# A change to a kernel

A Trainium2 kernel in raw Bass. Each change is traced through the code before it is run; then its result is given, and at the end why.

## The inputs

From the reference program:

~~~python
kernel_name = 'mk_metaformer_d2_conv_nhwc512_r4_8b817d'
~~~

The reference program's inputs, by name, type and shape:

~~~text
x: float32 [16, 16, 16, 128]
L0_conv_kernel: float32 [3, 3, 16, 128]
L0_conv_bias: float32 [128]
L0_ffn_W_router: float32 [128, 32]
L0_ffn_b_router: float32 [32]
L0_ffn_W_up: float32 [8, 128, 341]
L0_ffn_b_up: float32 [8, 341]
L0_ffn_W_down: float32 [32, 341, 128]
L0_ffn_b_down: float32 [32, 128]
L1_conv_qkv_w: float32 [384, 128]
L1_conv_qkv_b: float32 [384]
L1_conv_bias_table: float32 [225, 16]
L1_ffn_gate_w: float32 [8, 128]
L1_ffn_w1: float32 [8, 384, 128]
L1_ffn_w3: float32 [8, 384, 128]
L1_ffn_w2: float32 [8, 128, 384]
~~~

## The kernel

This version passes the check below. Parts that the changes do not touch are left out, as marked.

~~~python
from contextlib import ExitStack, contextmanager
import concourse.bass as bass
from concourse import mybir
F32 = mybir.dt.float32
F16 = mybir.dt.float16
I32 = mybir.dt.int32
BF16 = mybir.dt.bfloat16
ALU = mybir.AluOpType
ACT = mybir.ActivationFunctionType
AX = mybir.AxisListType
P = 128
IMAGES, SIDE = 16, 16
TOKENS = IMAGES * SIDE * SIDE
TILES = TOKENS // P
BLOCKS = TILES // 4
PAD = SIDE + 2
TAPS = 9
EXPERTS_B, GROUPS_B = 32, 8
CAP = TOKENS // EXPERTS_B
FF_B = 341
CHUNKS_B = [(0, 128), (128, 128), (256, FF_B - 256)]
DOWN_B = [P, P, FF_B - 2 * P + 1]
ROW_B = P + EXPERTS_B
HEADS, HDIM, WIN = 16, 8, 64
SCALE = HDIM ** -0.5
CHUNKS_C = 4
EXPERTS_D, FF_D = 8, 384
CHUNKS_D = FF_D // P
PAIRS = 2 * TOKENS
WORD_D = 8
EARLY_D = 6
TILES_D = PAIRS // P + EXPERTS_D
RUN_D = TILES_D - 1
ROWS_D = 6
OUT_D = 6
X_AHEAD = 4
ID_SHIFT = 2048
RANK_DIGITS, DIGIT_BITS = 3, 10
STRIDES = [4 ** k for k in reversed(range(DIGIT_BITS // 2))]
SEG = TOKENS // 4
def constants():
# ... lines 42 to 65 left out
    parts["slot_hi"] = np.broadcast_to(np.tile(np.repeat(np.arange(8), 16), 2), (P, 8 * EXPERTS_B))
    parts["slot_lo"] = np.broadcast_to(np.repeat(np.arange(16), EXPERTS_B), (P, 16 * EXPERTS_B))
    def candidates(stride):
        return np.array([0, stride, 2 * stride, 0.5 - 3 * stride])
# ... lines 70 to 80 left out
def window_mask():
    import numpy as np
    region = np.zeros((SIDE, SIDE))
    cuts = (slice(0, -8), slice(-8, -4), slice(-4, None))
    for a, hs in enumerate(cuts):
        for b, ws in enumerate(cuts):
            region[hs, ws] = 3 * a + b
    win = region.reshape(2, 8, 2, 8).transpose(0, 2, 1, 3).reshape(2, 2, WIN)
    return (-100.0 * (win[:, :, :, None] != win[:, :, None, :])).astype(np.float32).reshape(2, P, WIN)
class Tally:
    def __init__(self):
        self.base, self.steps, self.i, self.per = 0, 0, None, 0
    def next(self):
        self.steps += 1
        return self.now()
    def now(self):
        if self.i is None:
            return self.base + self.steps
        return self.i * self.per + (self.base + self.steps)
    @contextmanager
    def loop(self, eng, rounds, per):
        self.base, self.steps = self.base + self.steps, 0
        with eng.Fori(0, rounds) as i:
            self.i, self.per = i, per
            yield i
            assert self.steps == per, (self.steps, per)
        self.base, self.steps, self.i = self.base + rounds * per, 0, None
def short_pipeline(n, parts):
    for k in range(n + max(lag for _, lag in parts)):
        for fn, lag in parts:
            if 0 <= k - lag < n:
                fn(k - lag)
def metaformer(nc, const_at, x, conv_w, conv_b, w_router, router_bias, w_up, up_bias, w_down,
               qkv_w, qk_bias, v_bias, rel_bias, mask, gate_w, w1, w3, w2, const, out):
    with ExitStack() as ctx:
        def sb(name, shape, dt=F32):
            return ctx.enter_context(nc.sbuf_tensor(name, shape, dt))
        def sem(name):
            return ctx.enter_context(nc.semaphore(name))
        def dram(name, shape, dt=F32):
            return nc.dram_tensor(name, shape, dt, kind="Internal").ap()
        psum = ctx.enter_context(nc.psum_tensor("psum", [P, 8, 512], F32))
# ... lines 123 to 132 left out
        def C(name):
            a, b = const_at[name]
            return cst[:, a:b]
# ... lines 136 to 160 left out
        xn = sb("xn", [P, 2, 4, P])
        xt = sb("xt", [P, 2, 512])
        conv_sb = sb("conv_sb", [P, TAPS, P])
        conv_bs = sb("conv_bs", [P, 1])
# ... lines 165 to 180 left out
        gw = sb("gw", [P, EXPERTS_D])
        w13_sb = sb("w13_sb", [P, EXPERTS_D, 2, FF_D])
        w2_sb = sb("w2_sb", [P, EXPERTS_D, CHUNKS_D, P])
        TE = [P, TILES, EXPERTS_D]
        lg = sb("lg", TE)
# ... lines 186 to 196 left out
        weight1, weight2 = weights[:, 0, :], weights[:, 1, :]
        weights_i = sb("weights_i", [P, 2, TILES])
        n_tile = sb("n_tile", [P, EXPERTS_D, TILES])
        n_run = sb("n_run", [P, EXPERTS_D, TILES])
# ... lines 201 to 212 left out
        PT = [P, 2 * TILES]
# ... lines 214 to 229 left out
        yx_d, at = shared(arena, at, [P, OUT_D, 2, P])
        w2_t, at = shared(arena, at, [P, 4, CHUNKS_D, P])
        w13_t, _ = shared(arena_b, 0, [P, 3, 2, FF_D])
        back1 = extra
        back2 = scratch[:, 0:TILES * P].rearrange("p (t c) -> p t c", c=P)
# ... lines 235 to 285 left out
        dve_seq = sem("dve_seq")
        dve_n = Tally()
        s_zero = sem("s_zero")
        s_pad = sem("s_pad")
        a_sqrt, b_sqrt, c_sqrt, d_sqrt = (sem(f"{s}_sqrt") for s in "abcd")
        a_var, b_var, c_var, d_var = (sem(f"{s}_var") for s in "abcd")
        a_xn = sem("a_xn")
        a_tr = sem("a_tr")
        a_pad = sem("a_pad")
        a_conv = sem("a_conv")
        a_relu = sem("a_relu")
        a_back = sem("a_back")
        a_res = sem("a_res")
        b_xn, b_tr, b_xt, b_logit = (sem(f"b_{s}") for s in ("xn", "tr", "xt", "logit"))
        b_tab = sem("b_tab")
        b_sub, b_exp, b_gate, b_gtab, b_gtr = (sem(f"b_{s}") for s in ("sub", "exp", "gate", "gtab", "gtr"))
        b_cnt, b_sum, b_tot, b_off, b_pos, b_ptr = (sem(f"b_{s}") for s in ("cnt", "sum", "tot", "off", "pos", "ptr"))
        b_oh, b_ohmm, b_ids, b_idt, b_idx, b_int, b_key, b_digit, b_cand, b_sign, b_won, b_higher, b_nsum = (
            sem(f"b_{s}") for s in ("oh", "ohmm", "ids", "idt", "idx", "int", "key", "digit", "cand", "sign", "won",
                                    "higher", "nsum"))
        b_xg, b_xgt, b_up, b_act, b_down, b_y = (
            sem(f"b_{s}") for s in ("xg", "xgt", "up", "act", "down", "y"))
        b_w = [sem(f"b_w{i}") for i in range(2)]
        b_gath = [sem(f"b_gath{i}") for i in range(4)]
        b_sc = [sem(f"b_sc{i}") for i in range(2)]
        b_init = sem("b_init")
        b_one = sem("b_one")
        b_ohhi, b_ohid = sem("b_ohhi"), sem("b_ohid")
        done = sem("done")
        c_ld = [sem(f"c_ld{i}") for i in range(4)]
        (c_sum, c_rel, c_one, c_xn, c_tr, c_xt, c_qkv, c_q, c_k, c_v, c_s, c_sb, c_mx, c_sub, c_exp, c_pt,
         c_pe, c_av, c_o, c_res, c_va, c_vb, c_qb, c_rs) = (sem(f"c_{s}") for s in (
             "sum", "rel", "one", "xn", "tr", "xt", "qkv", "q", "k", "v", "s", "sb", "mx", "sub", "exp",
             "pt", "pe", "av", "o", "res", "va", "vb", "qb", "rs"))
        (d_xn, d_tr, d_xt, d_log, d_dm, d_ex, d_sel, d_pre, d_map, d_oh, d_ohp, d_oht, d_inv, d_idx) = (
            sem(f"d_{s}") for s in ("xn", "tr", "xt", "log", "dm", "ex", "sel", "pre", "map", "oh", "ohp", "oht",
                                    "inv", "idx"))
        d_tab = sem("d_tab")
        d_lane = sem("d_lane")
        d_wt, d_wi, d_ximg, d_xback = (sem(f"d_{n}") for n in ("wt", "wi", "ximg", "xback"))
        c_st = sem("c_st")
        f_scaled = sem("f_scaled")
        e_tr, e_xt, e_h1, e_h3, e_silu, e_act, e_yp, e_y, e_w, e_w2 = (
            sem(f"e_{s}") for s in ("tr", "xt", "h1", "h3", "silu", "act", "yp", "y", "w", "w2"))
        e_ld = [sem(f"e_ld{i}") for i in range(ROWS_D)]
        e_st = [sem(f"e_st{i}") for i in range(OUT_D)]
        f_back = [sem(f"f_back{i}") for i in range(BLOCKS)]
        f_sum = sem("f_sum")
        x_v = x.rearrange("(t p) c -> p t c", p=P)
        out_v = out.rearrange("(t p) c -> p t c", p=P)
        block = ctx.enter_context(nc.Block())
        CONV_LOADS = [(conv_sb[:], conv_w.rearrange("p (t c) -> p t c", t=TAPS)), (conv_bs[:], conv_b)]
        LOADS = [(cst[:, P:], const[:, P:]), (wr_sb[:], w_router), (br_sb[:], router_bias.partition_broadcast(P)),
                 (bu_sb[:], up_bias),
                 (wqkv[:], qkv_w), (qkb[:], qk_bias), (vb_sb[:], v_bias.partition_broadcast(P)), (rel[:, 0, :], rel_bias),
                 (rel[:, 1, :], rel_bias), (msk[:], mask.rearrange("h p j -> p h j")), (gw[:], gate_w),
                 (w13_sb[:, :, 0, :], w1), (w13_sb[:, :, 1, :], w3), (w2_sb[:], w2)]
        def reload(queue, src, dst):
            src_v = src.rearrange("(t p) c -> p t c", p=P)
            for c in range(4):
                queue.dma_start(dst[:, 8 * c:8 * c + 8], src_v[:, 8 * c:8 * c + 8]).then_inc(c_ld[c], 16)
        def tile_experts(engine):
            words = nc.values_load_multi_w_load_instructions(packed_i[0:1, :], engines=(engine,),
                                                             min_val=0, max_val=8 ** WORD_D - 1)[1]
            return lambda t: (words[t // WORD_D] >> (3 * (t % WORD_D))) & 7
        @block.sync
        def _(sp):
            for c in range(4):
                sp.dma_start(x_tok[:, 8 * c:8 * c + 8, :], x_v[:, 8 * c:8 * c + 8, :]).then_inc(ld_x[c], 16)
            for dst, src in LOADS:
                sp.dma_start(dst, src).then_inc(ld_w, 16)
            sp.wait_ge(s_zero, 1)
            for c in range(4):
                sp.dma_start(y_odd.rearrange("(p line) c -> p (line c)", p=P)[:, 1024 * c:1024 * (c + 1)],
                             zeros[:]).then_inc(b_init, 16)
            tab_v = table.rearrange("(t p) c -> p t c", p=P)
            for n in range(BLOCKS):
                sp.wait_ge(b_xn, n + 1)
                sp.dma_start(tab_v[:, 4 * n:4 * n + 4, 0:P], xn[:, 1]).then_inc(b_tab, 16)
            sp.wait_ge(a_res, BLOCKS)
            y_windows = y_even.rearrange("(t win line col) k -> line win col t k", win=2, line=8, col=8)
            for r in range(8):
                for w in range(2):
                    at = 16 * r + 8 * w
                    sp.dma_start(y_windows[r, w], x_tok[at:at + 8]).then_inc(b_init, 16)
            sp.wait_ge(b_gate, 1)
# ... lines 372 to 396 left out
            for b in range(OUT_D):
                sp.wait_ge(e_st[b], 16 * len(range(b, RUN_D, OUT_D)))
            for n in range(BLOCKS):
                for k, dst in enumerate((back1, back2)):
# ... lines 401 to 407 left out
        def _(pool):
# ... lines 409 to 415 left out
            def fetch(e):
                nc.gpsimd.indirect_dma_start(
                    out=rows_b[:, e // 4 % 4, e % 4, :], out_offset=None, in_=table[:, :],
                    in_offset=bass.IndirectOffsetOnAxis(ap=idx[:, e:e + 1], axis=0),
                    bounds_check=last_row, oob_is_err=True,
                ).then_inc(b_gath[e // 4 % 4], 16)
            def add_rows(e):
                pool.wait_ge(b_y, e // 4 + 1)
                if e > 1:
                    pool.wait_ge(b_sc[e % 2], 16 * (e // 2))
                nc.gpsimd.indirect_dma_start(
                    out=(y_even, y_odd)[e % 2][:, :],
                    out_offset=bass.IndirectOffsetOnAxis(ap=idx_w[:, e:e + 1], axis=0),
                    in_=y_b[:, e // 4 % 2, e % 4, :], in_offset=None, bounds_check=last_row,
                    oob_is_err=True, compute_op=ALU.add,
                ).then_inc(b_sc[e % 2], 16)
            LAG = 3
# ... lines 433 to 445 left out
            def value_bias(t):
                pool.wait_ge(c_xn, t + 1)
                xs = x_tok[:, t:t + 1, :]
                nc.gpsimd.tensor_tensor(xs, xs, vb_sb[:].unsqueeze(1), ALU.add).then_inc(c_vb, 1)
            def values(t):
                pool.wait_ge(c_va, t + 1)
                if t > 1:
                    pool.wait_ge(c_av, t - 1)
                nc.gpsimd.tensor_tensor(
                    v_x[:, t % 2, :, :, :, 0:HDIM].rearrange("p w a h d -> p (w a) h d"),
                    extra[:, t:t + 1, :].rearrange("p o (a d) -> p (o a) d", d=HDIM).unsqueeze(2)
                    .to_broadcast([P, 16, 2, HDIM]),
                    C("half").unsqueeze(1).unsqueeze(3).to_broadcast([P, 16, 2, HDIM]), ALU.mult).then_inc(c_v, 1)
            def minus_peak(t):
                pool.wait_ge(c_mx, t + 1)
                v = score[:, t % 2, :].rearrange("p (h j) -> p h j", j=WIN)
                nc.gpsimd.tensor_tensor(v, v, peak[:, t % 2, :].unsqueeze(2).to_broadcast([P, HEADS, WIN]),
                                        ALU.subtract).then_inc(c_sub, 1)
            def residual(t):
                pool.wait_ge(c_o, t + 1)
                pool.wait_ge(c_vb, t + 1)
                xs = x_tok[:, t:t + 1, :]
                nc.gpsimd.tensor_tensor(xs, xs, att[:, t % 2:t % 2 + 1, :], ALU.add).then_inc(c_res, 1)
# ... lines 469 to 479 left out
            def gather(t):
                if ROWS_D <= t < ROWS_D + X_AHEAD:
                    pool.wait_ge(e_tr, t - ROWS_D + 1)
                if t >= ROWS_D + X_AHEAD:
                    pool.wait_ge(e_yp, t - ROWS_D - X_AHEAD + 1)
                nc.gpsimd.indirect_dma_start(
                    out=rows_d[:, t % ROWS_D, :], out_offset=None, in_=normed[:, :],
                    in_offset=bass.IndirectOffsetOnAxis(ap=gather_i[:, t:t + 1], axis=0),
                    bounds_check=last_token, oob_is_err=True).then_inc(e_ld[t % ROWS_D], 16)
            def scatter(t):
                pool.wait_ge(e_y, t + 1)
                nc.gpsimd.indirect_dma_start(
                    out=results[:, :],
                    out_offset=bass.IndirectOffsetOnAxis(ap=dest_i[:, t:t + 1], axis=0),
                    in_=yx_d[:, t % OUT_D, 0, :], in_offset=None, bounds_check=last_result,
                    oob_is_err=True).then_inc(e_st[t % OUT_D], 16)
            AHEAD = 6
            for t in range(AHEAD):
                gather(t)
            pool.wait_ge(d_idx, 2)
            for t in range(RUN_D):
                if t + AHEAD < RUN_D:
                    gather(t + AHEAD)
                if t > 0:
                    scatter(t - 1)
            scatter(RUN_D - 1)
        @block.vector
        def _(dve):
            def stats_of(tiles):
                for t in range(tiles.start, tiles.stop):
                    ins = nc.vector.bn_stats(stats[:, t, :], x_tok[:, t, :])
                ins.then_inc(dve_seq, 1)
                dve.wait_ge(dve_seq, dve_n.next())
# ... lines 513 to 526 left out
            def inverse_root(tiles, sqrt_done, n):
                dve.wait_ge(sqrt_done, n)
                nc.vector.reciprocal(rstd[:, tiles], std[:, tiles]).then_inc(dve_seq, 1)
                dve.wait_ge(dve_seq, dve_n.next())
            def norm(dst, t):
                return nc.vector.tensor_scalar(dst, x_tok[:, bass.ds(t, 1), :], mean[:, bass.ds(t, 1)],
                                               rstd[:, bass.ds(t, 1)], ALU.subtract, ALU.mult)
            def block_variance(n, var_ready, eps):
                tiles = slice(4 * n, 4 * n + 4)
                stats_of(tiles)
                variance(tiles, var_ready, eps)
            def block_norm(n, slot, sqrt_done, ready):
                inverse_root(slice(4 * n, 4 * n + 4), sqrt_done, n + 1)
                for k in range(4):
                    ins = norm(xn[:, slot, k, :], 4 * n + k)
                ins.then_inc(ready, 1)
            def variance_a(n):
                if n % 2 == 0:
                    dve.wait_ge(ld_x[n // 2], 16)
                block_variance(n, a_var, 1e-6)
            def norm_a(n):
                if n > 0:
                    dve.wait_ge(a_tr, n)
                block_norm(n, 0, a_sqrt, a_xn)
            def residual(n):
                dve.wait_ge(a_back, n + 1)
                dve.wait_ge(a_xn, n + 1)
                xs = x_tok[:, 4 * n:4 * n + 4, :]
                nc.vector.tensor_tensor(xs, psum[:, 4 + n % 2, :].rearrange("p (t c) -> p t c", c=P), xs,
                                        ALU.add).then_inc(a_res, 1)
            def variance_b(n):
                dve.wait_ge(a_res, n + 1)
                block_variance(n, b_var, 1e-5)
            def norm_b(n):
                if n > 0:
                    dve.wait_ge(b_tr, n)
                    dve.wait_ge(b_tab, 16 * n)
                block_norm(n, 1, b_sqrt, b_xn)
# ... lines 565 to 592 left out
            def banks(row):
                return row.rearrange("p (a n) -> p a n", a=2)
# ... lines 595 to 601 left out
            def rank_rounds(d):
# ... lines 603 to 618 left out
                dve.wait_ge(b_cand, len(STRIDES) * (d + 1) + d + 1)
                nc.vector.tensor_scalar(thr_digit[:, bass.ds(d, 1)], cand[:, 0:1], -1.0, None,
                                        ALU.add).then_inc(dve_seq, 1)
                dve_n.next()
# ... lines 623 to 625 left out
            with dve_n.loop(dve, RANK_DIGITS - 1, len(STRIDES) + 3) as d:
# ... lines 627 to 630 left out
                dve.wait_ge(b_digit, RANK_DIGITS)
                nc.vector.scalar_tensor_tensor(key[:], key[:], cand[:, 0:1], digit16[:, bass.ds(d + 1, 1)],
                                               ALU.is_equal, ALU.mult).then_inc(dve_seq, 1)
                dve_n.next()
# ... lines 635 to 681 left out
            with dve.Fori(0, TILES // 4) as i:
                for k in range(4):
                    u, b = 4 * i + k, k
                    dve.wait_ge(b_ohmm, u + 1)
                    nc.vector.tensor_tensor(oh_hi[:, b], hi16[:, bass.ds(u, 1), :].rearrange("p o (h e) -> p (o h) e", h=2)
                                            .unsqueeze(2).to_broadcast([P, 2, 8, 16]),
                                            slot_hi[:], ALU.is_equal).then_inc(b_ohhi, 1)
                    nc.vector.tensor_tensor(oh_lo[:, b], lo16[:, bass.ds(u, 1), :].to_broadcast([P, 16, EXPERTS_B]),
                                            slot_lo[:], ALU.is_equal).then_inc(b_oh, 1)
            dve.wait_ge(b_ohmm, 4 + TILES)
# ... lines 692 to 713 left out
            def group_rows(g):
                dve.wait_ge(b_xg, g + 1)
                if g > 1:
                    dve.wait_ge(b_up, 3 * g - 3)
                nc.vector.tensor_copy(xt[:, g % 2, :], psum[:, g % 2, :]).then_inc(b_xgt, 1)
            group_rows(0)
            for g in range(GROUPS_B):
# ... lines 721 to 731 left out
            def heads(ap):
                return ap.rearrange("p (h j) -> p h j", j=WIN)
# ... lines 734 to 740 left out
            def chunk(c):
                return slice(8 * c, 8 * c + 8)
            def chunk_variance(c):
                dve.wait_ge(c_sum, c + 1)
                stats_of(chunk(c))
                variance(chunk(c), c_var, 1e-6)
            def chunk_scale(c):
                inverse_root(chunk(c), c_sqrt, c + 1)
                nc.vector.scalar_tensor_tensor(recentre[:, chunk(c)], mean[:, chunk(c)], -1.0, rstd[:, chunk(c)],
                                               ALU.mult, ALU.mult).then_inc(c_rs, 1)
            def later_chunks(t):
                if 2 < t <= CHUNKS_C + 1:
                    chunk_scale(t - 2)
                if 0 < t < CHUNKS_C:
                    chunk_variance(t)
# ... lines 756 to 760 left out
            def keys(t):
                b = t % 2
                dve.wait_ge(c_q, t + 1)
                dve.wait_ge(c_va, t + 1)
                if t > 1:
                    dve.wait_ge(c_s, t - 1)
                nc.vector.scalar_tensor_tensor(
                    k_x[:, b], psum[:, 1, P:2 * P].unsqueeze(1).to_broadcast([P, 4, P]), qkb[:, 1:2],
                    C("head_of_4").unsqueeze(2).to_broadcast([P, 4, P]),
                    ALU.add, ALU.mult).then_inc(c_k, 1)
            def add_bias(t):
                b = t % 2
                dve.wait_ge(c_s, t + 1)
                if t > 1:
                    dve.wait_ge(c_exp, t - 1)
                nc.vector.tensor_tensor(score[:, b, :].rearrange("p (q n) -> p q n", q=4),
                                        psum[:, 2:6, 0:4 * WIN],
                                        rel[:, b, :].rearrange("p (q n) -> p q n", q=4), ALU.add).then_inc(c_sb, 1)
            def find_peak(t):
                b = t % 2
                dve.wait_ge(c_sb, t + 1)
                nc.vector.tensor_reduce(peak[:, b, :], heads(score[:, b, :]), AX.X, ALU.max).then_inc(c_mx, 1)
            def normalize(t):
                b = t % 2
                dve.wait_ge(c_av, t + 1)
                if t > 1:
                    dve.wait_ge(c_res, t - 1)
                o = psum[:, 0, P:P + HEADS * (HDIM + 1)].rearrange("p (h d) -> p h d", d=HDIM + 1)
                nc.vector.reciprocal(inv_sum[:, b, :], o[:, :, HDIM]).then_inc(c_one, 1)
                dve.wait_ge(c_one, 2 + t + 1)
                nc.vector.tensor_tensor(att[:, b, :].rearrange("p (h d) -> p h d", d=HDIM), o[:, :, 0:HDIM],
                                        inv_sum[:, b, :].unsqueeze(2).to_broadcast([P, HEADS, HDIM]),
                                        ALU.mult).then_inc(c_o, 1)
            def tile_stats(t):
                dve.wait_ge(c_res, t + 1)
                nc.vector.bn_stats(stats[:, t:t + 1, :], x_tok[:, t:t + 1, :]).then_inc(c_st, 1)
            early, late = slice(0, 4 * EARLY_D), slice(4 * EARLY_D, TILES)
            def norm_block(n):
                dve.wait_ge(c_v, 4 * n + 4)
                for k in range(4):
                    ins = norm(extra[:, 4 * n + k:4 * n + k + 1, :], 4 * n + k)
                ins.then_inc(d_xn, 1)
            def early_norm(t):
                if t == early.stop - 1:
                    dve.wait_ge(c_st, early.stop)
                    variance(early, d_var, 1e-5)
                first = early.stop + 1
                if t == first:
                    inverse_root(early, d_sqrt, 1)
                if first <= t < first + EARLY_D:
                    norm_block(t - first)
# ... lines 812 to 818 left out
            def link(ins):
                ins.then_inc(dve_seq, 1)
                dve.wait_ge(dve_seq, dve_n.next())
            def wide(ap):
                return ap.unsqueeze(2).to_broadcast(TE)
# ... lines 824 to 830 left out
            def best(top_of, onehot):
                link(nc.vector.tensor_reduce(top_of[:], lg[:], AX.X, ALU.max))
                link(nc.vector.tensor_tensor(hit[:], lg[:], wide(top_of[:]), ALU.is_equal))
                link(nc.vector.tensor_tensor(hit[:], hit[:], rank8, ALU.mult))
                link(nc.vector.tensor_reduce(rank[:], hit[:], AX.X, ALU.max))
                link(nc.vector.tensor_tensor(onehot[:], rank8, wide(rank[:]), ALU.is_equal))
# ... lines 837 to 860 left out
            for k, onehot in enumerate((first, second)):
                link(nc.vector.tensor_tensor(hit[:], slot_f[:], onehot[:], ALU.mult))
                link(nc.vector.tensor_reduce(slot_of[:, k, :], hit[:], AX.X, ALU.add))
            link(nc.vector.tensor_copy(slot_i[:], slot_of[:]))
            pair_list = "p k t -> p (k t)"
            link(nc.vector.tensor_scalar(part_i[:], slot_i[:], P - 1, None, ALU.bitwise_and))
            link(nc.vector.tensor_copy(slot_lane[:], part_i[:].rearrange(pair_list)))
            link(nc.vector.tensor_scalar(part_i[:], slot_i[:], 7, None, ALU.arith_shift_right))
            link(nc.vector.tensor_copy(slot_tile[:], part_i[:].rearrange(pair_list)))
            for k in range(2):
                pairs = slice(TILES * k, TILES * (k + 1))
                n_p = [P, TILES, TILES_D]
                nc.vector.tensor_tensor(oh_tile[:, pairs, :], tile_no_b[:].unsqueeze(1).to_broadcast(n_p),
                                        slot_tile[:, pairs].unsqueeze(2).to_broadcast(n_p),
                                        ALU.is_equal).then_inc(d_oh, 1)
                nc.vector.tensor_tensor(oh_lane[:, pairs, :], lane_b[:].unsqueeze(1).to_broadcast([P, TILES, P]),
                                        slot_lane[:, pairs].unsqueeze(2).to_broadcast([P, TILES, P]),
                                        ALU.is_equal).then_inc(d_lane, 1)
            link(nc.vector.tensor_tensor(past[:], C("tile_no").unsqueeze(2).to_broadcast([P, TILES_D, EXPERTS_D]),
                                         end_tile[:].unsqueeze(1).to_broadcast([P, TILES_D, EXPERTS_D]), ALU.is_ge))
            link(nc.vector.tensor_reduce(tile_e[:], past[:], AX.X, ALU.add))
            link(nc.vector.tensor_scalar(tile_e[:], tile_e[:], float(EXPERTS_D - 1), None, ALU.min))
            link(nc.vector.tensor_tensor(digits[:], tile_e[:].rearrange("p (n d) -> p n d", d=WORD_D),
                                         C("digit").unsqueeze(1).to_broadcast([P, TILES_D // WORD_D, WORD_D]),
                                         ALU.mult))
            link(nc.vector.tensor_reduce(packed[:], digits[:], AX.X, ALU.add))
            nc.vector.tensor_copy(packed_i[:], packed[:]).then_inc(d_map, 1)
            dve.wait_ge(d_inv, 1)
            link(nc.vector.tensor_copy(pair_f[:], psum[:, 4, 0:TILES_D]))
            link(nc.vector.scalar_tensor_tensor(pair_f[:], psum[:, 4, TILES_D:2 * TILES_D], float(P), pair_f[:],
                                                ALU.mult, ALU.add))
            link(nc.vector.tensor_scalar(gather_i[:], pair_f[:], float(TOKENS - P), None, ALU.add))
            nc.vector.tensor_scalar(gather_i[:], gather_i[:], TOKENS - 1, None, ALU.bitwise_and).then_inc(d_idx, 1)
            link(nc.vector.scalar_tensor_tensor(dest_f[:], pair_f[:], 0.0, C("spare_row"), ALU.is_equal, ALU.mult))
            link(nc.vector.tensor_tensor(dest_f[:], dest_f[:], pair_f[:], ALU.add))
            link(nc.vector.tensor_scalar(dest_i[:], dest_f[:], float(-P), None, ALU.add))
            nc.vector.tensor_scalar(dest_row[:], dest_i[:], 7 * 8, 1, ALU.bitwise_and, ALU.logical_shift_left)
            link(nc.vector.tensor_scalar(dest_win[:], dest_i[:], WIN, 3, ALU.bitwise_and, ALU.arith_shift_right))
            link(nc.vector.tensor_scalar(dest_i[:], dest_i[:], (1 << 15) - P + 7, None, ALU.bitwise_and))
            link(nc.vector.tensor_tensor(dest_row[:], dest_row[:], dest_win[:], ALU.bitwise_or))
            nc.vector.tensor_tensor(dest_i[:], dest_i[:], dest_row[:], ALU.bitwise_or).then_inc(d_idx, 1)
            dve.wait_ge(d_wi, 1)
            link(nc.vector.tensor_copy(weights_i[:].rearrange("p k t -> p (k t)"), psum[:, 7, 0:2 * TILES]))
            dve.wait_ge(d_map, 1)
            expert_of = tile_experts(mybir.EngineType.DVE)
            def tile_weights(t):
                nc.vector.tensor_copy(w13_t[:, t % 3], w13_sb[:, bass.ds(expert_of(t), 1), :, :]
                                      .rearrange("p e k h -> p (e k) h")).then_inc(e_w, 1)
            def down_weights(t):
                if t > 3:
                    dve.wait_ge(e_yp, t - 3)
                nc.vector.tensor_copy(w2_t[:, t % 4], w2_sb[:, bass.ds(expert_of(t), 1), :, :]
                                      .rearrange("p e k h -> p (e k) h")).then_inc(e_w2, 1)
            def product(t):
                b = t % 3
                dve.wait_ge(e_silu, t + 1)
                dve.wait_ge(e_h3, t + 1)
                if t > 2:
                    dve.wait_ge(e_yp, t - 2)
                nc.vector.tensor_tensor(act_d[:, b, :], silu_d[:, b, :], psum[:, 4 + b, 0:FF_D],
                                        ALU.mult).then_inc(e_act, 1)
            for t in range(3):
                tile_weights(t)
            for t in range(2):
                down_weights(t)
            for t in range(RUN_D):
                product(t)
                if t + 3 < RUN_D:
                    tile_weights(t + 3)
                if t + 2 < RUN_D:
                    down_weights(t + 2)
            dve.wait_ge(d_xback, 16)
            for n in range(BLOCKS):
                dve.wait_ge(f_back[n], 16 * 2)
                for t in range(4 * n, 4 * n + 4):
                    ins = nc.vector.scalar_tensor_tensor(x_tok[:, t, :], back1[:, t, :], weights_i[:, 0, t:t + 1],
                                                         x_tok[:, t, :], ALU.mult, ALU.add)
                link(ins)
                dve.wait_ge(f_scaled, n + 1)
                tiles = slice(4 * n, 4 * n + 4)
                nc.vector.tensor_tensor(x_tok[:, tiles, :], x_tok[:, tiles, :], back2[:, tiles, :],
                                        ALU.add).then_inc(f_sum, 1)
        @block.scalar
        def _(act):
            act.dma_start(ident, const[:, 0:P]).then_inc(ld_ident, 16)
            for dst, src in CONV_LOADS:
                act.dma_start(dst, src).then_inc(ld_conv, 16)
            def chunk_root(c):
                act.wait_ge(c_var, c + 1)
                nc.scalar.activation(std[:, 8 * c:8 * c + 8], var_eps[:, 8 * c:8 * c + 8],
                                     ACT.Sqrt).then_inc(c_sqrt, 1)
            def later_roots(t):
                if 1 < t <= CHUNKS_C:
                    chunk_root(t - 1)
            def block_root(n, var_ready, sqrt_done):
                act.wait_ge(var_ready, n + 1)
                nc.scalar.activation(std[:, 4 * n:4 * n + 4], var_eps[:, 4 * n:4 * n + 4],
                                     ACT.Sqrt).then_inc(sqrt_done, 1)
            def pad(n):
                if n == 0:
                    act.wait_ge(s_pad, 1)
                act.wait_ge(a_tr, n + 1)
                nc.scalar.copy(xpad[:, 2 * n:2 * n + 2, 1:SIDE + 1, 1:SIDE + 1],
                               psum[:, 0, :].rearrange("p (n a c) -> p n a c", n=2, a=SIDE)).then_inc(a_pad, 1)
            def relu(n):
                if n == 0:
                    act.wait_ge(ld_conv, 16 * len(CONV_LOADS))
                act.wait_ge(a_conv, n + 1)
                if n > 1:
                    act.wait_ge(a_back, n - 1)
                nc.scalar.activation(conv_t[:, n % 2, :], psum[:, 2 + n % 2, :], ACT.Relu,
                                     bias=conv_bs[:, 0:1]).then_inc(a_relu, 1)
            def evac_b(n):
                act.wait_ge(b_tr, n + 1)
                if n > 1:
                    act.wait_ge(b_logit, n - 1)
                nc.scalar.copy(xt[:, n % 2, :], psum[:, 1, :]).then_inc(b_xt, 1)
            short_pipeline(BLOCKS, [(lambda n: block_root(n, a_var, a_sqrt), 0), (pad, 0), (relu, 2),
                                    (lambda n: block_root(n, b_var, b_sqrt), 4), (evac_b, 5)])
# ... lines 980 to 995 left out
            with act.Fori(0, TILES // 4) as i:
                for k in range(4):
# ... lines 998 to 1000 left out
                    nc.scalar.activation(oh_id[:, b].rearrange("p h a e -> p (h a e)"),
                                         oh_hi[:, b].rearrange("p h a e -> p (h a e)"), ACT.Copy,
                                         scale=cst[:, bass.ds(token0 + u, 1)]).then_inc(b_ohid, 1)
            act.wait_ge(b_one, 1)
            for g in range(GROUPS_B):
# ... lines 1006 to 1017 left out
            def norm_tile(t):
                if t % 8 == 0:
                    act.wait_ge(c_rs, t // 8 + 1)
                if t > 1:
                    act.wait_ge(c_tr, t - 1)
                nc.scalar.activation(xn[:, t % 2, 0, :], x_tok[:, t, :], ACT.Identity, bias=recentre[:, t:t + 1],
                                     scale=rstd[:, t:t + 1]).then_inc(c_xn, 1)
            def evac_normed(t):
                act.wait_ge(c_tr, t + 1)
                if t > 1:
                    act.wait_ge(c_qkv, t - 1)
                nc.scalar.copy(xt[:, t % 2, 0:P], psum[:, 0, 0:P]).then_inc(c_xt, 1)
            def evac_query_value(t):
                act.wait_ge(c_qkv, t + 1)
                if t > 1:
                    act.wait_ge(c_s, t - 1)
                nc.scalar.activation(q_t[:, t % 2, :], psum[:, 1, 0:P], ACT.Identity, bias=qb_scaled[:, 0:1],
                                     scale=SCALE).then_inc(c_q, 1)
                nc.scalar.copy(extra[:, t, :], psum[:, 1, 2 * P:3 * P]).then_inc(c_va, 1)
            def exponent(t):
                b = t % 2
                act.wait_ge(c_sub, t + 1)
                if t > 1:
                    act.wait_ge(c_pt, 2 * t - 2)
                nc.scalar.activation(prob[:, b, :], score[:, b, :], ACT.Exp).then_inc(c_exp, 1)
            def evac_prob(t):
                b = t % 2
                if t > 1:
                    act.wait_ge(c_av, t - 1)
                for h in range(2):
                    act.wait_ge(c_pt, 2 * t + h + 1)
                    nc.scalar.copy(prob_t[:, b, 512 * h:512 * h + 512], psum[:, 6 + h, :]).then_inc(c_pe, 1)
            def evac_block(n):
                act.wait_ge(d_tr, n + 1)
                nc.scalar.copy(xt[:, n % 2, :], psum[:, 3 + n % 2, :]).then_inc(d_xt, 1)
            def early_block(t):
                if t == 4 * EARLY_D + 3:
                    act.wait_ge(d_var, 1)
                    nc.scalar.activation(std[:, 0:4 * EARLY_D], var_eps[:, 0:4 * EARLY_D],
                                         ACT.Sqrt).then_inc(d_sqrt, 1)
                if t == TILES - 1:
                    evac_block(0)
            def late_root():
                act.wait_ge(d_var, 2)
                nc.scalar.activation(std[:, 4 * EARLY_D:], var_eps[:, 4 * EARLY_D:], ACT.Sqrt).then_inc(d_sqrt, 1)
            act.sem_inc(d_xt, 2)
            short_pipeline(TILES, [(norm_tile, 0), (evac_query_value, 2), (evac_normed, 1), (later_roots, 0),
                                   (exponent, 5), (evac_prob, 6), (early_block, 6)])
            for n in range(1, BLOCKS):
                if n == EARLY_D - 1:
                    late_root()
                evac_block(n)
            act.wait_ge(d_dm, 1)
            nc.scalar.activation(ratio[:], ratio[:], ACT.Exp).then_inc(d_ex, 1)
            for k in range(2):
                pairs = slice(TILES * k, TILES * (k + 1))
                act.wait_ge(d_oh, k + 1)
                nc.scalar.activation(oh_value[:, pairs, 0, :], oh_tile[:, pairs, :], ACT.Copy,
                                     scale=C("partition")).then_inc(d_ohp, 1)
            def first_rows(t):
                act.wait_ge(e_tr, t + 1)
                nc.scalar.copy(yx_d[:, (t - X_AHEAD) % OUT_D, 1, :], psum[:, 7 * (t % 2), P:2 * P]).then_inc(e_xt, 1)
            def silu(t):
                act.wait_ge(e_h1, t + 1)
                if t > 2:
                    act.wait_ge(e_act, t - 2)
                nc.scalar.activation(silu_d[:, t % 3, :], psum[:, 1 + t % 3, 0:FF_D], ACT.Silu).then_inc(e_silu, 1)
            def evac_y(t):
                act.wait_ge(e_yp, t + 1)
                if t >= OUT_D:
                    act.wait_ge(e_st[t % OUT_D], 16 * (t // OUT_D))
                n = 2 * P if t + X_AHEAD < RUN_D else P
                nc.scalar.copy(yx_d[:, t % OUT_D].rearrange("p k c -> p (k c)")[:, 0:n],
                               psum[:, 7 * (t % 2), 0:n]).then_inc(e_y, 1)
            for t in range(X_AHEAD):
                first_rows(t)
            for t in range(2):
                silu(t)
            for t in range(RUN_D):
                if t + 2 < RUN_D:
                    silu(t + 2)
                evac_y(t)
            for n in range(BLOCKS):
                act.wait_ge(f_back[n], 16 * 2)
                for t in range(4 * n, 4 * n + 4):
                    ins = nc.scalar.activation(back2[:, t, :], back2[:, t, :], ACT.Copy, scale=weights_i[:, 1, t:t + 1])
                ins.then_inc(f_scaled, 1)
        @block.tensor
        def _(pe):
            def transpose(dst, src):
                return nc.tensor.transpose(dst, src, ident)
            def transpose_a(n):
                pe.wait_ge(a_xn, n + 1)
                if n == 0:
                    pe.wait_ge(ld_ident, 16)
                if n > 0:
                    pe.wait_ge(a_pad, n)
                for k in range(4):
                    ins = transpose(psum[:, 0, P * k:P * (k + 1)], xn[:, 0, k, :])
                ins.then_inc(a_tr, 1)
            def convolve(n):
                if n == 0:
                    pe.wait_ge(ld_conv, 16 * len(CONV_LOADS))
                pe.wait_ge(a_pad, n + 1)
                if n > 1:
                    pe.wait_ge(a_relu, n - 1)
                for tap in range(TAPS):
                    dy, dx = tap // 3, tap % 3
                    ins = nc.tensor.matmul(psum[:, 2 + n % 2, :], conv_sb[:, tap, :],
                                           xpad[:, 2 * n:2 * n + 2, dy:dy + SIDE, dx:dx + SIDE],
                                           start=tap == 0, stop=tap == TAPS - 1)
                ins.then_inc(a_conv, 1)
            def transpose_back(n):
                pe.wait_ge(a_relu, n + 1)
                if n > 1:
                    pe.wait_ge(a_res, n - 1)
                for k in range(4):
                    ins = transpose(psum[:, 4 + n % 2, P * k:P * (k + 1)], conv_t[:, n % 2, P * k:P * (k + 1)])
                ins.then_inc(a_back, 1)
            def transpose_b(n):
                pe.wait_ge(b_xn, n + 1)
                if n > 0:
                    pe.wait_ge(b_xt, n)
                for k in range(4):
                    ins = transpose(psum[:, 1, P * k:P * (k + 1)], xn[:, 1, k, :])
                ins.then_inc(b_tr, 1)
            def route(n):
                if n == 0:
                    pe.wait_ge(ld_w, 16 * len(LOADS))
                pe.wait_ge(b_xt, n + 1)
                for k in range(4):
                    t = 4 * n + k
                    ins = nc.tensor.matmul(psum[:, 6 + t // 16, EXPERTS_B * (t % 16):EXPERTS_B * (t % 16 + 1)],
                                           xt[:, n % 2, P * k:P * (k + 1)], wr_sb[:], start=True, stop=True)
                ins.then_inc(b_logit, 1)
            short_pipeline(BLOCKS, [(transpose_a, 0), (transpose_b, 5), (convolve, 1), (transpose_back, 2),
# ... lines 1154 to 1173 left out
            def higher(d):
                pe.wait_ge(b_higher, d + 1)
                nc.tensor.matmul(psum[:, 3, 4:5], same16[:], n_higher[:], start=True, stop=True,
                                 skip_group_check=True).then_inc(b_nsum, 1)
# ... lines 1178 to 1207 left out
            def group_rows(g):
                pe.wait_ge(b_gath[g % 4], 64 * (g // 4) + 64)
                if g > 1:
                    pe.wait_ge(b_xgt, g - 1)
                for k in range(4):
                    ins = transpose(psum[:, g % 2, P * k:P * (k + 1)], rows_b[:, g % 4, k, 0:P])
                ins.then_inc(b_xg, 1)
            def group_up(g):
                pe.wait_ge(b_xgt, g + 1)
                pe.wait_ge(b_w[g % 2], 32 * (g // 2 + 1))
                for c, (f, n) in enumerate(CHUNKS_B):
                    if g > 0:
                        pe.wait_ge(b_act, 3 * g - 2 + c)
                    nc.tensor.matmul(psum[0:n, 2 + c, :], wu_sb[:, g % 2, f:f + n], xt[:, g % 2, :], start=True,
                                     stop=True).then_inc(b_up, 1)
            def group_down(g):
# ... lines 1224 to 1239 left out
            def products(t):
# ... lines 1241 to 1244 left out
                for k in range(2):
                    nc.tensor.matmul(psum[:, 1, P * k:P * (k + 1)], wqkv[:, P * k:P * (k + 1)], xt[:, b, 0:P],
                                     start=True, stop=True)
                for w in range(2):
                    for h in range(2):
                        o = psum[WIN * h:WIN * h + WIN, 1, 2 * P + WIN * w:2 * P + WIN * (w + 1)]
                        cols = slice(2 * P + WIN * h, 2 * P + WIN * (h + 1))
                        ins = nc.tensor.matmul(o, xt[:, b, WIN * w:WIN * (w + 1)], wqkv[:, cols], start=True, stop=True)
                ins.then_inc(c_qkv, 1)
            def transpose_normed(t):
                pe.wait_ge(c_xn, t + 1)
                if t > 0:
                    pe.wait_ge(c_xt, t)
                if t > 6:
                    pe.wait_ge(c_o, t - 6)
                transpose(psum[:, 0, 0:P], xn[:, t % 2, 0, :]).then_inc(c_tr, 1)
# ... lines 1261 to 1273 left out
            def transpose_prob(t):
                pe.wait_ge(c_exp, t + 1)
                for h in range(2):
                    if t > 0:
                        pe.wait_ge(c_pe, 2 * t + h - 1)
                    for k in range(4):
                        at = 512 * h + P * k
                        ins = transpose(psum[:, 6 + h, P * k:P * (k + 1)], prob[:, t % 2, at:at + P])
                    ins.then_inc(c_pt, 1)
# ... lines 1283 to 1297 left out
            def gate_block(n):
                if n == 0:
                    pe.wait_ge(c_sb, TILES)
                if n < BLOCKS:
                    pe.wait_ge(d_xn, n + 1)
                    pe.wait_ge(d_xt, n + 1)
                    for k in range(4):
                        ins = transpose(psum[:, 3 + n % 2, P * k:P * (k + 1)], extra[:, 4 * n + k, :])
                    ins.then_inc(d_tr, 1)
                if n > 0:
                    pe.wait_ge(d_xt, 2 + n)
                    for k in range(4):
                        t = 4 * (n - 1) + k
                        ins = nc.tensor.matmul(psum[:, 2, EXPERTS_D * t:EXPERTS_D * (t + 1)],
                                               xt[:, (n - 1) % 2, P * k:P * (k + 1)], gw[:], start=True, stop=True)
                    ins.then_inc(d_log, 1)
            def early_gate(t):
                if t >= TILES - 3:
                    gate_block(t - (TILES - 3))
            short_pipeline(TILES, [(products, 2), (transpose_normed, 1), (transpose_prob, 6), (scores, 3),
                                   (weigh_values, 7), (early_gate, 7)])
            for n in range(3, BLOCKS + 1):
                gate_block(n)
            pe.wait_ge(d_sel, 1)
            flat = chosen[:].rearrange("p t e -> p (t e)")
            nc.tensor.matmul(psum[:, 3, 0:256], tri_b[:], flat, start=True, stop=True)
            nc.tensor.matmul(psum[:, 3, 256:512], ones_b[:], flat, start=True, stop=True).then_inc(d_pre, 1)
            pe.wait_ge(d_wt, 1)
            nc.tensor.matmul(psum[:, 7, 0:2 * TILES], C("to_window"), weights[:].rearrange("p k t -> p (k t)"),
                             start=True, stop=True).then_inc(d_wi, 1)
            for j in range(2 * TILES):
                if j % TILES == 0:
                    pe.wait_ge(d_lane, j // TILES + 1)
                    pe.wait_ge(d_oht, j // TILES + 1)
                    pe.wait_ge(d_ohp, j // TILES + 1)
                ins = nc.tensor.matmul(psum[:, 4, 0:2 * TILES_D], oh_lane[:, j, :],
                                       oh_value[:, j].rearrange("p a n -> p (a n)"), start=j == 0,
                                       stop=j == 2 * TILES - 1)
            ins.then_inc(d_inv, 1)
            pe.wait_ge(d_map, 1)
            pe.wait_ge(d_idx, 2)
            def rows_t(t):
                pe.wait_ge(e_ld[t % ROWS_D], 16 * (t // ROWS_D + 1))
                if t == 1:
                    pe.wait_ge(e_w, 1)
                if 2 <= t < X_AHEAD + 2:
                    pe.wait_ge(e_xt, t - 1)
                if t >= X_AHEAD + 2:
                    pe.wait_ge(e_y, t - X_AHEAD - 1)
                ins = transpose(psum[:, 7 * (t % 2), P:2 * P], rows_d[:, t % ROWS_D, :])
                if t < X_AHEAD:
                    ins.then_inc(e_tr, 1)
            def up(t):
                b = t % 3
                x_t = yx_d[:, (t - X_AHEAD) % OUT_D, 1, :]
                pe.wait_ge(e_w, t + 1)
                if t < X_AHEAD:
                    pe.wait_ge(e_xt, t + 1)
                else:
                    pe.wait_ge(e_y, t - X_AHEAD + 1)
                if t > 2:
                    pe.wait_ge(e_silu, t - 2)
                for c in range(0, FF_D, P):
                    ins = nc.tensor.matmul(psum[:, 1 + b, c:c + P], w13_t[:, b, 0, c:c + P], x_t,
                                           start=True, stop=True)
                ins.then_inc(e_h1, 1)
                if t > 2:
                    pe.wait_ge(e_act, t - 2)
                for c in range(0, FF_D, P):
                    ins = nc.tensor.matmul(psum[:, 4 + b, c:c + P], w13_t[:, b, 1, c:c + P], x_t,
                                           start=True, stop=True)
                ins.then_inc(e_h3, 1)
            def down(t):
                pe.wait_ge(e_w2, t + 1)
                pe.wait_ge(e_act, t + 1)
                if t > 1:
                    pe.wait_ge(e_y, t - 1)
                for k in range(CHUNKS_D):
                    ins = nc.tensor.matmul(psum[:, 7 * (t % 2), 0:P], act_d[:, t % 3, P * k:P * (k + 1)],
                                           w2_t[:, t % 4, k, :], start=k == 0, stop=k == CHUNKS_D - 1)
                ins.then_inc(e_yp, 1)
            for t in range(X_AHEAD):
                rows_t(t)
            for t in range(2):
                up(t)
            for t in range(RUN_D):
                if t + 2 < RUN_D:
                    up(t + 2)
                if t + X_AHEAD < RUN_D:
                    rows_t(t + X_AHEAD)
                down(t)
_IN_NAMES = ["x", "conv_w", "conv_b", "w_router", "b_router", "w_up", "b_up", "w_down",
             "qkv_w", "qk_bias", "v_bias", "rel_bias", "mask", "gate_w", "w1", "w3", "w2", "const"]
def lay_out(inputs):
    import numpy as np
    a = {k: np.asarray(v) for k, v in inputs.items()}
    k = a["L0_conv_kernel"]
    width = k.shape[2]
    conv = np.zeros((P, TAPS, P), k.dtype)
    for g in range(P // width):
        s = slice(g * width, (g + 1) * width)
        conv[s, :, s] = k.reshape(TAPS, width, P)[:, :, s].transpose(1, 0, 2)
    up = a["L0_ffn_W_up"]
    b_up = np.zeros((GROUPS_B, 3 * P), up.dtype)
    b_up[:, :FF_B] = a["L0_ffn_b_up"]
    down = np.zeros((EXPERTS_B, 3 * P, P), up.dtype)
    down[:, :FF_B] = a["L0_ffn_W_down"]
    down[:, FF_B] = a["L0_ffn_b_down"]
    w0 = np.stack(np.meshgrid(np.arange(8), np.arange(8), indexing="ij")).reshape(2, -1)
    rel = w0[:, :, None] - w0[:, None, :] + 7
    rel = rel[0] * 15 + rel[1]
    bias = a["L1_conv_bias_table"][rel].transpose(0, 2, 1)
    qb = a["L1_conv_qkv_b"]
    w2 = a["L1_ffn_w2"]
    v_cols = np.arange(P).reshape(HEADS // 2, 2, HDIM).transpose(1, 0, 2).ravel()
    qkv_cols = np.concatenate([np.arange(2 * P), 2 * P + v_cols])
    return {
# ... lines 1415 to 1429 left out
        "w3": a["L1_ffn_w3"].transpose(2, 0, 1),
        "w2": w2.transpose(2, 0, 1).reshape(CHUNKS_D, P, EXPERTS_D, P).transpose(1, 2, 0, 3),
    }
def kernel(**inputs):
    import numpy as _np
    import concourse.bacc as _bacc
    from concourse import mybir as _mybir
    from concourse.bass_utils import run_bass_kernel_spmd as _run
    nc = _bacc.Bacc("TRN2", target_bir_lowering=False, num_devices=1)
# ... lines 1439 to 1441 left out
    for name in _IN_NAMES:
        a = _np.ascontiguousarray(laid[name])
        arrays[f"in_{name}_dram"] = a
        args.append(nc.dram_tensor(f"in_{name}_dram", a.shape, _mybir.dt.from_np(a.dtype), kind="ExternalInput").ap())
    args.append(nc.dram_tensor("out_0_dram", (TOKENS, P), F32, kind="ExternalOutput").ap())
# ... lines 1447 to 1450 left out
~~~

## The check

Each version is built for the chip and then run in the instruction-level simulator with its race detector on. The run must end, and the outputs must be finite and agree with the reference within bounds. A version can fail by a data race, a semaphore race, a deadlock, NaN or inf, wrong values, a read of memory that it has not written, or a refusal by the build. The simulator fills memory that was never written with NaN and refuses most reads of bytes that still belong to an earlier tile. The race detector takes semaphore waits and drains, with what follows from them, as order. Queue order serves between TensorE's matmuls and transposes, except in the row-tile case below; on another engine it does not order a compute instruction's write after an earlier compute instruction's read, whatever the distance. It also counts as data races, when nothing orders them, two engines on one PSUM bank and 32-partition quadrant, reads included; two matmuls from different row tiles of one tiling mode into one bank and quadrant; and two Pool instructions in which different Q7 cores both read or both write the same 16 partitions, the cores being counted from each operand's start partition. A wait on an engine's compute instruction covers its earlier compute instructions. Most reads of SBUF or PSUM bytes last written under another tensor's name are refused, padding included.

## Change 1, to the kernel above

~~~diff
--- before.py
+++ after.py
@@ -901,16 +901,6 @@
             nc.vector.tensor_tensor(dest_i[:], dest_i[:], dest_row[:], ALU.bitwise_or).then_inc(d_idx, 1)
             dve.wait_ge(d_wi, 1)
             link(nc.vector.tensor_copy(weights_i[:].rearrange("p k t -> p (k t)"), psum[:, 7, 0:2 * TILES]))
-            dve.wait_ge(d_map, 1)
-            expert_of = tile_experts(mybir.EngineType.DVE)
-            def tile_weights(t):
-                nc.vector.tensor_copy(w13_t[:, t % 3], w13_sb[:, bass.ds(expert_of(t), 1), :, :]
-                                      .rearrange("p e k h -> p (e k) h")).then_inc(e_w, 1)
-            def down_weights(t):
-                if t > 3:
-                    dve.wait_ge(e_yp, t - 3)
-                nc.vector.tensor_copy(w2_t[:, t % 4], w2_sb[:, bass.ds(expert_of(t), 1), :, :]
-                                      .rearrange("p e k h -> p (e k) h")).then_inc(e_w2, 1)
             def product(t):
                 b = t % 3
                 dve.wait_ge(e_silu, t + 1)
@@ -919,16 +909,8 @@
                     dve.wait_ge(e_yp, t - 2)
                 nc.vector.tensor_tensor(act_d[:, b, :], silu_d[:, b, :], psum[:, 4 + b, 0:FF_D],
                                         ALU.mult).then_inc(e_act, 1)
-            for t in range(3):
-                tile_weights(t)
-            for t in range(2):
-                down_weights(t)
             for t in range(RUN_D):
                 product(t)
-                if t + 3 < RUN_D:
-                    tile_weights(t + 3)
-                if t + 2 < RUN_D:
-                    down_weights(t + 2)
             dve.wait_ge(d_xback, 16)
             for n in range(BLOCKS):
                 dve.wait_ge(f_back[n], 16 * 2)
@@ -1077,6 +1059,20 @@
             def first_rows(t):
                 act.wait_ge(e_tr, t + 1)
                 nc.scalar.copy(yx_d[:, (t - X_AHEAD) % OUT_D, 1, :], psum[:, 7 * (t % 2), P:2 * P]).then_inc(e_xt, 1)
+            act.wait_ge(d_map, 1)
+            expert_of = tile_experts(mybir.EngineType.Activation)
+            def tile_weights(t):
+                if t > 2:
+                    act.wait_ge(e_h3, t - 2)
+                e = expert_of(t)
+                nc.scalar.copy(w13_t[:, t % 3], w13_sb[:, bass.ds(e, 1), :, :]
+                               .rearrange("p e k h -> p (e k) h")).then_inc(e_w, 1)
+            def down_weights(t):
+                if t > 3:
+                    act.wait_ge(e_yp, t - 3)
+                e = expert_of(t)
+                nc.scalar.copy(w2_t[:, t % 4], w2_sb[:, bass.ds(e, 1), :, :]
+                               .rearrange("p e k h -> p (e k) h")).then_inc(e_w2, 1)
             def silu(t):
                 act.wait_ge(e_h1, t + 1)
                 if t > 2:
@@ -1091,11 +1087,17 @@
                                psum[:, 7 * (t % 2), 0:n]).then_inc(e_y, 1)
             for t in range(X_AHEAD):
                 first_rows(t)
+                if t < 3:
+                    tile_weights(t)
+                    down_weights(t)
             for t in range(2):
                 silu(t)
             for t in range(RUN_D):
                 if t + 2 < RUN_D:
                     silu(t + 2)
+                if t + 3 < RUN_D:
+                    tile_weights(t + 3)
+                    down_weights(t + 3)
                 evac_y(t)
             for n in range(BLOCKS):
                 act.wait_ge(f_back[n], 16 * 2)
~~~

### Trace

**Step 1. The hunks.**
- Hunk 1 removes from the vector block `dve.wait_ge(d_map, 1)`, the load of the packed expert words, `tile_weights` (writes `w13_t[:, t % 3]`, increments `e_w`) and `down_weights` (writes `w2_t[:, t % 4]`, increments `e_w2`).
- Hunk 2 removes their calls: three and two in the prologue, `t + 3` and `t + 2` in the loop. Only `product(t)` stays.
- Hunk 3 adds both helpers to the scalar block, with `act.wait_ge(d_map, 1)`, a wait `e_h3 >= t - 2` for `t > 2`, and the old `e_yp >= t - 3` for `t > 3`.
- Hunk 4 calls both for t = 0, 1, 2 after `first_rows(t)`, then for `t + 3` between `silu(t + 2)` and `evac_y(t)`.

**Step 2. Operands and reads.** `nc.scalar.copy` takes SBUF to SBUF here, which ScalarE may do. `w13_sb` and `w2_sb` come from `LOADS`. PE waits `ld_w` for all of them in `route(0)`, and ACT follows PE through many semaphores. `packed_i` is written by the instruction that increments `d_map`, and ACT waits `d_map` before the load for `EngineType.Activation`. These close on the printed waits.

**Step 3. Does `w13_t` get overwritten early?** `tile_weights(3)` writes slot 0 and waits `e_h3 >= 1`. `up(0)` increments `e_h3` on its last matmul, after its w1 matmuls too. For t = 20, slot 2 was read by `up(17)`, whose increment makes `e_h3` 18, and the wait is `20 - 2 = 18`. TILES_D is 64 + 8 = 72 and RUN_D 71, so the last call is t = 70, slot 1, wait 68, satisfied by `up(67)`. Each reuse is ordered.

**Step 4. And `w2_t`?** The calls run one tile further ahead than before. `down_weights(3)` writes slot 3, fresh. `down_weights(4)` writes slot 0 and waits `e_yp >= 1`, given by `down(0)`. At t = 70, slot 2 was read by `down(66)`, count 67, and the wait is 67. Four slots suffice.

**Step 5. Can the new ACT order lock?**
- Prologue: `first_rows(0)` needs `e_tr` 1 from `rows_t(0)`. Then `tile_weights(0)` gives `e_w` 1, `rows_t(1)` can run, and `first_rows(1)` gets `e_tr` 2. `rows_t(2)` and `rows_t(3)` need `e_xt` 1 and 2, both supplied. PE then runs `up(0)` and `up(1)`, with `e_w` and `e_xt` present.
- Trip 0: `silu(2)` needs `up(2)`, with `e_w` 3 already given. `tile_weights(3)` needs `e_h3` 1, `down_weights(3)` nothing. `evac_y(0)` needs `down(0)`, whose `e_w2` 1 and `e_act` 1 arrive.
- Trip 20: `silu(22)` needs `up(22)`: `e_w` 23 came on ACT trip 19, and `e_y` 19, `e_silu` 20, `e_act` 20 are all behind. `tile_weights(23)` needs `e_h3` 21; `down_weights(23)` needs `e_yp` 20, from `down(19)`. None depends on a later ACT instruction.
- Last trips: weights stop after t = 67, which loads tile 70; `evac_y(70)` waits for `down(70)`, which needs `e_w2` 71, already given.
No cycle appears.

**Step 6. Who else used the removed order at the arena's start?** `w13_t` and `w2_t` lie in shared arenas whose layout is partly left out. ACT's `first_rows(0)` waits `e_tr` 1. PE increments it after `pe.wait_ge(d_idx, 2)` and after its inversion matmuls. The new writes therefore follow all DVE work through the second `d_idx` increment and all PE reads of `oh_lane` and `oh_value`. The DVE work not covered is what comes after `d_idx` 2: the copy into `weights_i`, whose source is PSUM.

**Step 7. What does that copy meet?** The surviving line is `nc.vector.tensor_copy(weights_i[:]..., psum[:, 7, 0:2 * TILES])`, a read of bank 7, columns 0 to 63, all four quadrants. PE next writes bank 7 in `rows_t(1)`: `transpose(psum[:, 7 * (t % 2), P:2 * P], ...)`, columns 128 to 255 of the same bank and quadrants. Its waits are `e_ld[1] >= 16` and `e_w >= 1`.

In the old code `e_w` 1 came from DVE's `tile_weights(0)`, issued after the `link` on the copy, which waited for its completion. That wait is otherwise redundant for `rows_t`, which reads no weights; it guarded bank 7.

**Step 8. Does any other path still order it?** The new `e_w` 1 comes from ACT. Before it, ACT waits `d_map` 1, incremented by DVE before the inversion is evacuated, and `e_tr` 1, which leads back to PE's `d_idx` 2. Both precede the copy in DVE's stream. `e_ld[1]` comes from a Pool gather; Pool's waits ahead of it in the printed lines are on earlier things, and an index wait cannot cover a copy issued after it. DVE's copy increments only `dve_seq`, on which PE's printed late lines do not wait. The next DVE signal PE sees is `e_act` from `product(0)`, awaited in `down(0)`, after `rows_t(1)`. PE's own `d_wi` orders matmul to copy, the opposite direction. Nothing orders the read before the transpose.

**Step 9. Does disjointness save it?** The columns differ, but the Trainium skill's PSUM page says that two engines on one bank and quadrant at once collide even at disjoint columns, and that guarding must be by bank and quadrant. The check counts that as a data race. ACT's `first_rows(1)` read of bank 7 is equally unordered with the DVE read, since it follows only `e_tr` 2.

**Step 10. Remaining places.** `down(1)` overwrites columns 0 to 127 of bank 7, but waits `e_act` 2, which follows the copy on DVE. `weights_i` is read by ACT at the end, after `e_yp` counts that depend on `product`. Both are ordered.

**Step 11. Weighing.** No deadlock or slot overrun was found. The lost edge from the `weights_i` copy to `rows_t(1)` holds on every schedule as missing order, whatever the timing. The forecast is a data race on PSUM bank 7 between the VectorE read and the TensorE transpose, with values probably right in a run that happens to keep them apart.

Verdict before the run: it fails with a data race (chance of passing: 4 in 100).

### Result

The version failed with a data race.

~~~text
PsumBankConflict: PSUM bank conflict (core 0): PE WRITE(psum) and the earlier DVE READ(psum) both use PSUM bank 7, partitions 0-31, and nothing orders them: the earlier instruction is DVE instruction #876 and engine PE is only synchronized with DVE instructions through #875.
Prior Instruction I-2560 : DVE TensorCopy wait:S[d_wi]>=1 out=[dt.float32@weights_i_set:[[64, 128], [1, 64]]] in=[dt.float32@psum_set+3584:[[4096, 128], [1, 64]]]  update:S[dve_seq]++1
Current Instruction I-8343 :  PE Matmult wait:S[e_w]>=1 out=[dt.float32@psum_set+3712:[[4096, 128], [1, 128]]] in=[dt.float32@cst_set:[[2123, 128], [1, 128]], dt.float32@arena_set+128:[[6144, 128], [1, 128]]] start_tensor_calc=True stop_tensor_calc=True is_transpose=True tile_size=(128, 128) tile_position=(0, 0)  update:S[e_tr]++1
~~~

## Trying a fix

Steps 7 and 8 found this fault: the earlier instruction, DVE #876, is the `weights_i` copy, while PE is synchronized only through #875; I-8343 is `rows_t(1)`, whose `e_w` wait now names ACT. A repair must make PE wait for that copy itself.

~~~diff
--- before.py
+++ after.py
@@ -901,5 +901,6 @@
             nc.vector.tensor_tensor(dest_i[:], dest_i[:], dest_row[:], ALU.bitwise_or).then_inc(d_idx, 1)
             dve.wait_ge(d_wi, 1)
-            link(nc.vector.tensor_copy(weights_i[:].rearrange("p k t -> p (k t)"), psum[:, 7, 0:2 * TILES]))
+            nc.vector.tensor_copy(weights_i[:].rearrange("p k t -> p (k t)"), psum[:, 7, 0:2 * TILES]).then_inc(d_wi, 1)
+            dve.wait_ge(d_wi, 2)
             def product(t):
                 b = t % 3
@@ -1342,5 +1343,5 @@
                 pe.wait_ge(e_ld[t % ROWS_D], 16 * (t // ROWS_D + 1))
                 if t == 1:
-                    pe.wait_ge(e_w, 1)
+                    pe.wait_ge(d_wi, 2)
                 if 2 <= t < X_AHEAD + 2:
                     pe.wait_ge(e_xt, t - 1)
~~~

PE raises `d_wi` to 1, and the copy, after waiting for that, raises it to 2. The wait in `rows_t(1)` therefore covers the bank 7 read, and ACT's `first_rows(1)` follows through `e_tr`. DVE keeps its own completion wait. The copy needs nothing later from PE, so no cycle arises, and `up` still waits on `e_w` for weights. The remaining risk is an arena overlap or a `d_wi` use in left-out lines, which looks small. Chance of passing: 85 in 100.

The patched version passed the check.

The run confirms that the new `d_wi` count leaves no race or deadlock the check finds; the patched version was not run on a chip. It cures the fault: `rows_t(1)` now waits for the copy itself. The weight copies stay on ScalarE, and no part of the change is given up. Replacing the `e_w` wait drops an order on weights that this transpose does not read. No other place to mend shows in the printed lines. That a repair must make PE wait for the copy itself is too strict: a wait of ScalarE for the copy before `tile_weights(0)` would also have ordered it, through the old `e_w` wait.

## Why change 1 failed

The deciding rule is on the Trainium skill's PSUM page: two engines using one bank in the same 32-partition quadrant need an order between them, even at disjoint columns. Before the change, the `e_w` wait gave that order only as a by-product of VectorE's instruction sequence.

A chip can be harmed: the page reports `PSUM_COLLISION` and wrong data for the reader when such accesses overlap, so `weights_i` could be corrupted. The copy can start soon after the second `d_idx`, while the transpose comes only after `rows_t(0)`, `first_rows(0)` and ScalarE's `tile_weights(0)`. An overlap therefore needs VectorE to be late, which no semaphore rules out; whether it occurs on a chip was not run.

The trace in hindsight. The forecast was right. Steps 7 and 8 decided it, and both hold: the guard of bank 7 was the count whose source had moved. The result settles the doubt of step 8, whether another path ordered the pair. Step 6 rested on the partly omitted arena layout, and step 8 on Pool's printed lines only. Step 9's second pair, ScalarE's read in `first_rows(1)`, is not in the message. In the patched version it is ordered, since its `e_tr` 2 comes from the transpose that waits for `d_wi` 2.

To carry over. When the producer of a semaphore moves to another engine, list each wait on it and ask what the old engine's earlier instructions were covering. A wait on a count whose data the waiter does not read, such as `e_w` in `rows_t(1)`, may be guarding a PSUM bank.
